# A change to a kernel

A Trainium2 kernel in Tile for eight cores. Each change is traced through the code before it is run; then its result is given, and at the end why.

## The inputs

From the reference program:

~~~python
kernel_name = 'mk_prb_d1_jaxref_r2_31404b'
~~~

The reference program's inputs, by name, type and shape, before any split over the cores:

~~~text
L0_attn_x: bfloat16 [4, 1024, 1024]
L0_attn_Wq: bfloat16 [1024, 1024]
L0_attn_Wv: bfloat16 [1024, 1024]
L0_attn_Wg: bfloat16 [1024, 1024]
L0_attn_Wo: bfloat16 [1024, 1024]
L0_attn_beta: bfloat16 [16]
L0_attn_ln_g: bfloat16 [1024]
L0_attn_ln_b: bfloat16 [1024]
L0_ffn_router_w: bfloat16 [64, 1024]
L0_ffn_w1: bfloat16 [64, 384, 1024]
L0_ffn_v1: bfloat16 [64, 384, 1024]
L0_ffn_w2: bfloat16 [64, 384, 1024]
~~~

## The kernel

This version passes the check below.

~~~python
from concourse import mybir
import concourse.bass as bass
from concourse.libnrt import PhysicalAddress, get_dma_mask_from_physical, logical_to_physical_core_id
BF = mybir.dt.bfloat16
F32 = mybir.dt.float32
I32 = mybir.dt.int32
U32 = mybir.dt.uint32
ALU = mybir.AluOpType
ACT = mybir.ActivationFunctionType
AX = mybir.AxisListType
GROUP = [list(range(8))]
D = 1024
NT = 512
NE = 64
EL = 8
F = 384
KB = 1024
SA = 192
SB = 320
CUT = 2 * SA
EARLY = 4 * CUT
def input_shard_spec():
    e = (("core_a", "core_b", "hbm"), None, None)
    return {"L0_ffn_w1": e, "L0_ffn_v1": e, "L0_ffn_w2": e}
def send_to_rank0(tc, cc, sends, sems):
    for arm in tc.SwitchCoreId([mybir.EngineType.Pool]):
        r = arm.logical % 8
        phys = [logical_to_physical_core_id(arm.logical - r + q, arm.node_id_4, trn_type="TRN2") for q in range(8)]
        masks = [get_dma_mask_from_physical(p, phys[0]) for p in phys]
        if r:
            pa = PhysicalAddress.from_phys(phys[0], node_id=arm.node_id_4)
            for sem, (_, parts) in zip(sems, sends):
                for land, src in parts:
                    cc.remote_dma(land[:, r, :], src, remote_sem=sem, pid=pa.pnc, routing_id=pa.rid,
                                  dma_engine_mask=masks[r])
        else:
            cc.wait_entry_barrier(synchronizes=[land for land, _ in sends])
            total = sum(bin(m).count("1") for m in masks[1:])
            for sem, (land, parts) in zip(sems, sends):
                cc.wait_inc(sem, total * len(parts), acquire=[land])
def kernel(tc, ins, outs):
    import contextlib
    nc = tc.nc
    out2d = outs[0].rearrange("b s d -> (b s) d")
    x2d = ins["L0_attn_x"].rearrange("b s d -> (b s) d")
    rw, w1, v1, w2 = (ins["L0_ffn_" + n] for n in ("router_w", "w1", "v1", "w2"))
    ET = mybir.EngineType
    dense = nc.dram_tensor("dense", [EARLY + 128, D], BF)
    sync_dep = mybir.DependencyInfo(mybir.DependencyClass.Sync, mybir.DependencyReason.DATA)
    def after(later, earlier):
        tc.add_manual_dep(later.ins, earlier.ins.name, sync_dep)
    loads = []
    def ld(dst, src, depth=2, transpose=False):
        i = (nc.sync.dma_start_transpose if transpose else nc.sync.dma_start)(dst, src)
        if depth and len(loads) >= depth:
            after(i, loads[-depth])
        loads.append(i)
        return i
    with contextlib.ExitStack() as st:
        big = st.enter_context(tc.sbuf_pool(name="big", bufs=1))
        cst = st.enter_context(tc.sbuf_pool(name="cst", bufs=1))
        tmp = st.enter_context(tc.sbuf_pool(name="tmp", bufs=2))
        psA = st.enter_context(tc.psum_pool(name="psA", bufs=4))
        psH = st.enter_context(tc.psum_pool(name="psH", bufs=2))
        st.enter_context(tc.manual_schedule(engines={ET.PE, ET.SP, ET.Pool, ET.DVE, ET.Activation}))
        def at(kb, shape, dt, name):
            return big.tile(shape, dt, name=name, offset=int(kb * KB))
        def ct(shape, dt, name):
            return cst.tile(shape, dt, name=name)
        def psa():
            return psA.tile([128, 512], F32, name="ps", tag="a")
        pid = nc.sync.partition_id()
        rowa = nc.sync.snap((pid // 2) * 1024 + (pid % 2) * SA)
        rowb = nc.sync.snap((pid // 2) * 1024 + CUT + (pid % 2) * SB)
        xtok = [at(104 + 2 * k, [128, D], BF, f"xtok{k}") for k in range(4)]
        ld(xtok[0][:], x2d[bass.ds(rowa, 128), :], depth=0)
        ld(xtok[1][0:64, :], x2d[bass.ds(rowa + 128, 64), :], depth=0)
        ld(xtok[1][64:128, :], x2d[bass.ds(rowb, 64), :], depth=0)
        ld(xtok[2][:], x2d[bass.ds(rowb + 64, 128), :], depth=0)
        ld(xtok[3][:], x2d[bass.ds(rowb + 192, 128), :], depth=0)
        rws = at(44, [64, D], BF, "rws")
        ld(rws[:], rw[:, :], depth=0)
        def load_w(n, kb, depth):
            t = at(kb, [128, 8, D], BF, "w" + n)
            i = [ld(t[:, 4 * hf:4 * hf + 4, :],
                    ins["L0_attn_W" + n][hf * 512:(hf + 1) * 512, :].rearrange("(c p) n -> p c n", p=128), depth)
                 for hf in range(2)]
            return t, i
        beta = ct([128, 8], BF, "beta")
        b2 = ins["L0_attn_beta"].rearrange("(c two) -> two c", two=2)
        for hh in range(2):
            ld(beta[hh * 64:(hh + 1) * 64, :], b2[hh:hh + 1, :].to_broadcast([64, 8]), depth=0)
        Wv, _ = load_w("v", 72, 0)
        Wg, _ = load_w("g", 88, 3)
        lngb = ct([128, 2, 8], BF, "lngb")
        for i, n in enumerate(("ln_g", "ln_b")):
            ld(lngb[:, i, :], ins["L0_attn_" + n].rearrange("(c p) -> p c", p=128), depth=3)
        zt = at(46, [128, 1024], BF, "zt")
        nc.vector.memset(zt[:], 0.0)
        ones = ct([128, 128], BF, "ones")
        nc.vector.memset(ones[:], 1.0)
        nhalf = ct([128, 1], F32, "nhalf")
        nc.vector.memset(nhalf[:], -0.5)
        mskb = ct([128, 2, NE], BF, "mskb")
        nc.vector.memset(mskb[:], 0.0)
        zflat = dense[:, :].rearrange("r d -> (r d)")
        zsize = [131072] * 13
        zoff = [sum(zsize[:i]) for i in range(len(zsize))]
        def zero(z, eng):
            n = zsize[z]
            return eng(zflat[zoff[z]:zoff[z] + n].rearrange("(p a f) -> p a f", p=128, f=1024),
                       zt[:].unsqueeze(1).to_broadcast([128, n // 131072, 1024]))
        warm = ct([128, 1], F32, "warm")
        nc.scalar.activation(warm[:], nhalf[:], ACT.Exp)
        pidg = nc.gpsimd.partition_id()
        ident = ct([128, 128], BF, "ident")
        nc.gpsimd.affine_select(out=ident[:], in_=ones[:], pattern=[[1, 128]], compare_op=ALU.is_equal, fill=0.0,
                                base=0, channel_multiplier=-1)
        tri = ct([128, 128], BF, "tri")
        nc.gpsimd.affine_select(out=tri[:], in_=ones[:], pattern=[[1, 128]], compare_op=ALU.is_gt, fill=0.0,
                                base=0, channel_multiplier=-1)
        iq = ct([128, 256], F32, "iq")
        nc.gpsimd.iota(iq[:], pattern=[[1, 256]], base=0, channel_multiplier=0, allow_small_or_imprecise_dtypes=True)
        ip = ct([128, 1], F32, "ip")
        nc.gpsimd.iota(ip[:], pattern=[[0, 1]], base=0, channel_multiplier=1, allow_small_or_imprecise_dtypes=True)
        RH = ct([128, EL, 68], BF, "RH")
        nc.gpsimd.tensor_copy(RH[:, :, 65], ip[:].to_broadcast([128, EL]))
        nc.gpsimd.memset(RH[:, :, 66:67], 1.0)
        rst = at(172, [128, EL, 32], F32, "rst")
        nc.gpsimd.memset(rst[:], 1.0)
        nc.gpsimd.memset(rst[:, :, 0:1], 0.0)
        ipi = ct([128, 1], I32, "ipi")
        nc.vector.tensor_copy(ipi[:], ip[:])
        plo = ct([128, 1], I32, "plo")
        nc.vector.tensor_single_scalar(plo[:], ipi[:], 7, op=ALU.bitwise_and)
        plf = ct([128, 1], F32, "plf")
        nc.vector.tensor_copy(plf[:], plo[:])
        jm = ct([128, 8], F32, "jm")
        nc.vector.tensor_scalar(jm[:], iq[:, :8], plf[:], None, op0=ALU.is_equal)
        phi = ct([128, 1], F32, "phi")
        nc.vector.tensor_tensor(phi[:], ip[:], plf[:], op=ALU.subtract)
        nc.vector.tensor_scalar(phi[:], phi[:], 0.125, 120.0, op0=ALU.mult, op1=ALU.add)
        selw = ct([128, 256], BF, "selw")
        nc.vector.tensor_scalar(selw[:], iq[:], phi[:], None, op0=ALU.is_equal)
        top = ct([128, 1], F32, "top")
        nc.vector.tensor_single_scalar(top[:], ip[:], 64.0, op=ALU.is_ge)
        sel1 = []
        for h in range(2):
            a, b = SA // 8 * h + 16, CUT // 8 + SB // 8 * h - 8
            nc.vector.tensor_single_scalar(phi[:], phi[:], float(a - (120 if h == 0 else SA // 8 * (h - 1) + 16)), op=ALU.add)
            ph_ = ct([128, 1], F32, f"ph{h}")
            nc.vector.scalar_tensor_tensor(ph_[:], top[:], float(b - a), phi[:], op0=ALU.mult, op1=ALU.add)
            sel1.append(ct([128, 128], BF, f"sel1{h}"))
            nc.vector.tensor_scalar(sel1[h][:], iq[:, :128], ph_[:], None, op0=ALU.is_equal)
        nc.vector.tensor_single_scalar(RH[:, :, 67], ip[:].to_broadcast([128, EL]), float(CUT // 8), op=ALU.is_ge)
        mv = ct([128, 4, 2], F32, "mv")
        rstd = ct([128, 4], F32, "rstd")
        xn = at(112, [128, 4, D], BF, "xn")
        xT = at(36, [128, 8, NT], BF, "xT")
        xnT = at(128, [128, 8, NT], BF, "xnT")
        rwT = ct([128, 8, NE], BF, "rwT")
        def transpose8(dst, src, copy, pool=None, tag="a"):
            pt = (pool or psA).tile([128, 8, 128], BF, name="pt" + tag, tag=tag)
            for c in range(8):
                nc.tensor.transpose(pt[:, c, :], src[:, c * 128:(c + 1) * 128], ident[:])
            copy(dst, pt[:])
        def raw_t(k):
            transpose8(xT[:, :, k * 128:(k + 1) * 128], xtok[k], nc.scalar.copy, psH, "hv"[k % 2])
        def norm_t(k, copy):
            transpose8(xnT[:, :, k * 128:(k + 1) * 128], xn[:, k, :], copy)
        def stats(k):
            stt = tmp.tile([128, 2, 6], F32, name="stt")
            for hf in range(2):
                nc.vector.bn_stats(stt[:, hf, :], xtok[k][:, hf * 512:(hf + 1) * 512])
            nc.vector.bn_aggr(mv[:, k, :], stt[:].rearrange("p a b -> p (a b)"))
            ve = tmp.tile([128, 1], F32, name="ve")
            nc.vector.tensor_scalar_add(ve[:], mv[:, k, 1:2], 1e-5)
            nc.gpsimd.tensor_tensor(rstd[:, k:k + 1], ve[:], nhalf[:, 0:1], op=ALU.pow)
        def normalise(k):
            nc.vector.tensor_scalar(xn[:, k, :], xtok[k][:], mv[:, k, 0:1], rstd[:, k:k + 1],
                                    op0=ALU.subtract, op1=ALU.mult)
        lam = ct([128, 8], F32, "lam")
        raw_t(0)
        stats(0)
        raw_t(1)
        stats(1)
        normalise(0)
        norm_t(0, nc.scalar.copy)
        raw_t(2)
        stats(2)
        normalise(1)
        norm_t(1, nc.scalar.copy)
        nc.scalar.activation(lam[:], beta[:], ACT.Exp, scale=-1.0)
        raw_t(3)
        stats(3)
        normalise(2)
        norm_t(2, nc.scalar.copy)
        normalise(3)
        norm_t(3, nc.vector.tensor_copy)
        pt = psA.tile([128, 8, 128], BF, name="pt", tag="a")
        for c in range(8):
            nc.tensor.transpose(pt[:, c, :NE], rws[:, c * 128:(c + 1) * 128], ident[:64, :64])
        nc.scalar.copy(rwT[:], pt[:, :, :NE])
        nc.vector.tensor_scalar_add(lam[:], lam[:], 1.0)
        nc.vector.reciprocal(lam[:], lam[:])
        lp32 = at(0, [128, 8, 256], F32, "lp32")
        nc.gpsimd.tensor_copy(lp32[:, :, 0], lam[:])
        w = 1
        while w < 256:
            nc.gpsimd.tensor_tensor(lp32[:, :, w:2 * w], lp32[:, :, 0:w],
                                    lp32[:, :, w - 1:w].to_broadcast([128, 8, w]), op=ALU.mult)
            w *= 2
        lampow = at(136, [128, 8, SB], BF, "lampow")
        lend = ct([128, 2, 8], F32, "lend")
        nc.gpsimd.tensor_copy(lend[:, 0, :], lp32[:, :, SA - 1])
        nc.gpsimd.tensor_tensor(lend[:, 1, :], lp32[:, :, 255], lp32[:, :, 63], op=ALU.mult)
        nc.gpsimd.tensor_tensor(lampow[:, :, 256:SB], lp32[:, :, 0:64],
                                lp32[:, :, 255:256].to_broadcast([128, 8, 64]), op=ALU.mult)
        y = at(141, [128, 8, NT], BF, "y")
        segs = ((0, SA), (SA, NT))
        vps = {}
        def v_mm(c, d0, d1):
            if c not in vps:
                vps[c] = psa()
            for d in range(d0, d1):
                nc.tensor.matmul(vps[c][:], lhsT=Wv[:, d, c * 128:(c + 1) * 128], rhs=xnT[:, d, :],
                                 start=d == 0, stop=d == 7)
        def scan(c):
            for a, z in segs:
                nc.vector.tensor_tensor_scan(y[:, c, a:z], lam[:, c:c + 1].to_broadcast([128, z - a]),
                                             vps[c][:, a:z], 0.0, op0=ALU.mult, op1=ALU.add)
        psr = psH.tile([128, 4, NE], F32, name="psr", tag="h")
        pss_ = psH.tile([128, 512], F32, name="pss_", tag="v")
        for c in range(2):
            v_mm(c, 0, 4)
        for c in range(8):
            nc.tensor.matmul(pss_[:, :NE], lhsT=ones[:], rhs=rwT[:, c, :], start=c == 0, stop=c == 7)
        srw = ct([128, NE], F32, "srw")
        nc.vector.tensor_copy(srw[:], pss_[:, :NE])
        for k in range(4):
            for c in range(8):
                nc.tensor.matmul(psr[:, k, :], lhsT=xT[:, c, k * 128:(k + 1) * 128], rhs=rwT[:, c, :],
                                 start=c == 0, stop=c == 7)
        for c in range(2):
            v_mm(c, 4, 8)
        for c in range(2, 4):
            v_mm(c, 0, 8)
        nm = ct([128, 4], F32, "nm")
        nc.vector.tensor_single_scalar(nm[:], mv[:, :, 0], -1.0, op=ALU.mult)
        lg = at(8, [128, 4, NE], F32, "lg")
        m8 = ct([128, 4, 8], F32, "m8")
        rep = at(9, [128, 4, NE], F32, "rep")
        msk = at(10, [128, 4, NE], F32, "msk")
        ex = at(11, [128, 4, NE], F32, "ex")
        bi = ct([128, 4], F32, "bi")
        sm = ct([128, 4], F32, "sm")
        for k in range(4):
            nc.vector.scalar_tensor_tensor(lg[:, k, :], srw[:], nm[:, k:k + 1], psr[:, k, :], op0=ALU.mult, op1=ALU.add)
        for k in range(4):
            nc.vector.max(m8[:, k, :], lg[:, k, :])
        nc.vector.scalar_tensor_tensor(bi[:], m8[:, :, 0], -1.0, rstd[:], op0=ALU.mult, op1=ALU.mult)
        for k in range(4):
            nc.scalar.activation(ex[:, k, :], lg[:, k, :], ACT.Exp, bias=bi[:, k:k + 1], scale=rstd[:, k:k + 1])
        for k in range(4):
            nc.vector.match_replace(rep[:, k, :], m8[:, k, :], lg[:, k, :], -3.0e38)
        nc.vector.tensor_tensor(msk[:], rep[:], lg[:], op=ALU.not_equal)
        nc.vector.tensor_tensor(ex[:], ex[:], msk[:], op=ALU.mult)
        nc.vector.tensor_reduce(sm[:], ex[:], axis=AX.X, op=ALU.add)
        nc.vector.reciprocal(sm[:], sm[:])
        for k in range(4):
            nc.vector.tensor_scalar(ex[:, k, :], ex[:, k, :], sm[:, k:k + 1], 1e-30, op0=ALU.mult, op1=ALU.max)
        Gs = ct([128, 8, 4, EL], BF, "Gs")
        nc.vector.tensor_tensor(Gs[:].rearrange("p s k e -> p k s e"), ex[:].rearrange("p k (s e) -> p k s e", s=8),
                                msk[:].rearrange("p k (s e) -> p k s e", s=8), op=ALU.mult)
        Gr = ct([128, 8, 4 * EL], BF, "Gr")
        with tc.collective(replica_groups=GROUP, shared_outs=[Gr[:]], sems=1) as cc:
            n = cc.remote_dma_broadcast_einops(Gr[:], Gs[:].rearrange("p s k e -> p s (k e)"), remote_sem=cc.sems[0],
                                               rearrange="R p S f -> S p R f")
            sent = cc.last_trigger
            cc.wait_inc(cc.sems[0], n, acquire=[Gr[:]])
        nc.scalar.copy(mskb[:, 0, :], msk[:, 0, :])
        nc.scalar.copy(mskb[0:64, 1, :], msk[0:64, 1, :])
        ew = {}
        def load_e(e, transposes=True, rest=True):
            o = (e % 4) * 18
            if rest:
                ew[e, 2] = at(o + 12, [128, 3, D], BF, f"w2s{e}")
                ld(ew[e, 2][:], w2[e].rearrange("(a p) d -> p a d", p=128))
            if transposes:
                for i, (kb, src) in enumerate(((o, w1), (o + 6, v1))):
                    ew[e, i] = at(kb, [128, 8, F], BF, f"w{i}T{e}")
                    ld(ew[e, i][:], src[e], transpose=True)
        for z in range(8):
            zero(z, lambda d, s_: ld(d, s_, 4))
        Wq, _ = load_w("q", 54, 3)
        for z in range(8, 13):
            zero(z, lambda d, s_: ld(d, s_, 4))
        load_e(0, transposes=False)
        load_e(1, transposes=False)
        gate = at(149, [128, 8, NT], BF, "gate")
        def gates(c):
            ps = psa()
            for d in range(8):
                nc.tensor.matmul(ps[:], lhsT=Wg[:, d, c * 128:(c + 1) * 128], rhs=xnT[:, d, :],
                                 start=d == 0, stop=d == 7)
            nc.scalar.activation(gate[:, c, :], ps[:], ACT.Silu)
        for c in range(8):
            scan(c)
            if c < 4:
                v_mm(c + 4, 0, 8)
        rg = at(48, [128, 8, 8, 32], BF, "rg")
        Grv = Gr[:].rearrange("p (b h) (k e) -> p k h b e", h=2, k=4)
        for j in range(8):
            o = [rg[:, h * 4:h * 4 + 4, j, :].rearrange("p k (b e) -> p k b e", b=4) for h in range(2)]
            for h in range(2):
                nc.scalar.activation(o[h], Grv[:, :, h, :, :], ACT.Copy, scale=jm[:, j:j + 1])
        nc.scalar.copy(lampow[:, :, 0:256], lp32[:])
        psG = psH.tile([128, 512], F32, name="psG", tag="h")
        for i, (h, k) in enumerate((h, k) for h in range(2) for k in range(4)):
            o = 120 - (SA // 8 * h if k == 0 else CUT // 8 + SB // 8 * h + 16 * k - 24)
            nc.tensor.matmul(psG[:, :256], lhsT=sel1[h][:] if k == 1 else selw[:, o:o + 128],
                             rhs=rg[:, h * 4 + k, :, :].rearrange("p j f -> p (j f)"), start=i == 0, stop=i == 7)
        ends = ct([128, 80], F32, "ends")
        nc.vector.tensor_copy(ends[:, 0:8], y[:, :, SA - 1])
        nc.vector.tensor_copy(ends[:, 8:16], y[:, :, NT - 1])
        ps = psa()
        for k in range(2):
            nc.tensor.matmul(ps[:, :NE], lhsT=ones[:], rhs=mskb[:, k, :], start=k == 0, stop=k == 1)
        nc.vector.tensor_copy(ends[:, 16:80], ps[:, :NE])
        eall = ct([128, 8, 80], F32, "eall")
        with tc.collective(replica_groups=GROUP, shared_outs=[eall[:]], sems=1) as cc:
            n = cc.remote_dma_broadcast_einops(eall[:], ends[:], remote_sem=cc.sems[0], repeat="R p f -> S p R f")
            cc.wait_inc(cc.sems[0], n, acquire=[eall[:]])
        Gt = at(52, [128, 32, EL], F32, "Gt")
        nc.vector.tensor_copy(Gt[:].rearrange("p j e -> p (j e)"), psG[:, :256])
        Ge = Gt[:].rearrange("p j e -> p e j")
        mk = at(53, [128, EL, 32], F32, "mk")
        nc.vector.tensor_single_scalar(mk[:], Ge, 0.0, op=ALU.is_gt)
        nc.scalar.copy(RH[:, :, 32:64], Ge)
        rel = at(171, [128, EL, 32], F32, "rel")
        nc.vector.tensor_tensor_scan(rel[:].rearrange("p e j -> p (e j)"), rst[:].rearrange("p e j -> p (e j)"),
                                     mk[:].rearrange("p e j -> p (e j)"), 0.0, op0=ALU.mult, op1=ALU.add)
        tot = ct([128, EL], BF, "tot")
        nc.vector.tensor_copy(tot[:], rel[:, :, 31])
        nc.scalar.copy(RH[:, :, 0:32], rel[:])
        gates(0)
        ps = psa()
        nc.tensor.matmul(ps[:, :EL], lhsT=tri[:], rhs=tot[:], start=True, stop=True)
        cpr = ct([128, EL], F32, "cpr")
        nc.vector.tensor_copy(cpr[:], ps[:, :EL])
        cin = ct([128, EL], F32, "cin")
        nc.vector.tensor_tensor(cin[:], cpr[:], tot[:], op=ALU.add)
        nc.vector.tensor_single_scalar(RH[:, :, 64], cpr[:], 200.0, op=ALU.min)
        ohb = at(8, [128, EL, 128], BF, "ohb")
        def onehot(e):
            oh = tmp.tile([128, 128], F32, name="oh")
            nc.vector.tensor_scalar(oh[:], iq[:, :128], cpr[:, e:e + 1], None, op0=ALU.is_ge)
            nc.vector.scalar_tensor_tensor(ohb[:, e, :], iq[:, :128], cin[:, e:e + 1], oh[:], op0=ALU.is_lt,
                                           op1=ALU.mult)
        slots = ct([128, EL, 68], F32, "slots")
        gates(1)
        for e in range(EL):
            onehot(e)
        gates(2)
        gates(3)
        for hf in range(2):
            ps = psa()
            for e4 in range(4):
                e = hf * 4 + e4
                nc.tensor.matmul(ps[:, e4 * 68:(e4 + 1) * 68], lhsT=ohb[:, e, :], rhs=RH[:, e, :], start=True, stop=True)
            nc.vector.tensor_copy(slots[:, hf * 4:hf * 4 + 4, :].rearrange("p e f -> p (e f)"), ps[:, :272])
        qr = ct([128, EL], F32, "qr")
        nc.vector.tensor_tensor(qr[:], ip[:].to_broadcast([128, EL]), slots[:, :, 64], op=ALU.subtract)
        le = at(169, [128, EL, 32], F32, "le")
        nc.vector.tensor_tensor(le[:], slots[:, :, 0:32], qr[:].unsqueeze(2).to_broadcast([128, EL, 32]), op=ALU.is_le)
        cnt = ct([128, EL], F32, "cnt")
        nc.vector.tensor_reduce(cnt[:], le[:], axis=AX.X, op=ALU.add)
        ci = ct([128, EL], I32, "ci")
        nc.vector.tensor_copy(ci[:], cnt[:])
        cb = ct([128, EL], I32, "cb")
        nc.vector.tensor_single_scalar(cb[:], ci[:], 3, op=ALU.bitwise_and)
        bfl = ct([128, EL], F32, "bfl")
        nc.vector.tensor_copy(bfl[:], cb[:])
        xr = ct([128, EL], F32, "xr")
        nc.vector.tensor_tensor(xr[:], cnt[:], bfl[:], op=ALU.subtract)
        nc.vector.tensor_single_scalar(xr[:], xr[:], 0.25, op=ALU.mult)
        nc.vector.scalar_tensor_tensor(xr[:], slots[:, :, 65], 8.0, xr[:], op0=ALU.mult, op1=ALU.add)
        nc.vector.scalar_tensor_tensor(xr[:], bfl[:], 1024.0, xr[:], op0=ALU.mult, op1=ALU.add)
        xi = ct([128, EL], U32, "xi")
        nc.vector.tensor_copy(xi[:], xr[:])
        xgr, xgT = {}, {}
        def gather(e):
            xgr[e] = at(112 + 2 * e, [128, D], BF, f"xg{e}")
            nc.gpsimd.indirect_dma_start(out=xgr[e][:], out_offset=None, in_=x2d,
                                         in_offset=bass.IndirectOffsetOnAxis(ap=xi[:, e:e + 1], axis=0))
        rs_ = {}
        def token_stats(e):
            xg = xgr[e]
            st6 = tmp.tile([128, 2, 6], F32, name="st6")
            for hf in range(2):
                nc.vector.bn_stats(st6[:, hf, :], xg[:, hf * 512:(hf + 1) * 512])
            mv2 = tmp.tile([128, 2], F32, name="mv2", bufs=4)
            nc.vector.bn_aggr(mv2[:], st6[:].rearrange("p a b -> p (a b)"))
            ve = tmp.tile([128, 1], F32, name="ve")
            nc.vector.tensor_scalar_add(ve[:], mv2[:, 1:2], 1e-5)
            rs = tmp.tile([128, 1], F32, name="rs", bufs=4)
            nc.gpsimd.tensor_tensor(rs[:], ve[:], nhalf[:, 0:1], op=ALU.pow)
            rs_[e] = (mv2, rs)
        def token_norm(e):
            xg, (mv2, rs) = xgr[e], rs_[e]
            nb = tmp.tile([128, 1], F32, name="nb")
            nc.vector.scalar_tensor_tensor(nb[:], mv2[:, 0:1], -1.0, rs[:], op0=ALU.mult, op1=ALU.mult)
            nc.scalar.activation(xg[:], xg[:], ACT.Identity, bias=nb[:], scale=rs[:])
        def token_t(e):
            xgT[e] = at(157 + 2 * e, [128, 8, 128], BF, f"xgT{e}")
            transpose8(xgT[e][:], xgr[e], nc.scalar.copy)
        bsel = ct([128, 2, 16], F32, "bsel")
        par = nc.gpsimd.snap((pidg // 2) * 2)
        nc.gpsimd.tensor_copy(bsel[:], eall[:, bass.ds(par, 2), 0:16])
        hf_ = ct([128, 1], F32, "hf_")
        nc.gpsimd.tensor_copy(hf_[:], iq[:, bass.ds(pidg % 2, 1)])
        for e in range(EL):
            gather(e)
        S = [bsel[:, 0, 0:8]]
        for g, (cc_, o) in enumerate(((1, 0), (0, 8))):
            t = ct([128, 8], F32, f"S{g}")
            nc.vector.tensor_tensor(t[:], lend[:, g, :], S[-1], op=ALU.mult)
            nc.vector.tensor_tensor(t[:], t[:], bsel[:, cc_, o:o + 8], op=ALU.add)
            S.append(t[:])
        cry = ct([128, 2, 8], F32, "cry")
        nc.vector.tensor_scalar(cry[:, 0, :], S[0], hf_[:], None, op0=ALU.mult)
        dS = ct([128, 8], F32, "dS")
        nc.vector.tensor_tensor(dS[:], S[2], S[1], op=ALU.subtract)
        nc.vector.scalar_tensor_tensor(cry[:, 1, :], dS[:], hf_[:], S[1], op0=ALU.mult, op1=ALU.add)
        def carry(c):
            for g, (a, z) in enumerate(segs):
                nc.vector.scalar_tensor_tensor(y[:, c, a:z], lampow[:, c, 0:z - a], cry[:, g, c:c + 1], y[:, c, a:z],
                                               op0=ALU.mult, op1=ALU.add)
        for c in range(4, 8):
            gates(c)
        for c in range(8):
            carry(c)
        ye, hT = {}, {}
        def hidden(e):
            ph = psH.tile([128, 512], F32, name="ph", tag="h")
            pv = psH.tile([128, 512], F32, name="pv", tag="v")
            for i, pt in enumerate((ph, pv)):
                for a in range(3):
                    for d in range(8):
                        nc.tensor.matmul(pt[:, a * 128:(a + 1) * 128], lhsT=ew[e, i][:, d, a * 128:(a + 1) * 128],
                                         rhs=xgT[e][:, d, :], start=d == 0, stop=d == 7)
            sl = tmp.tile([128, F], BF, name="sl")
            nc.scalar.activation(sl[:], ph[:, :F], ACT.Silu)
            hT[e] = tmp.tile([128, F], BF, name="hT")
            nc.vector.tensor_tensor(hT[e][:], pv[:, :F], sl[:], op=ALU.mult)
        load_e(0, rest=False)
        load_e(1, rest=False)
        load_e(2)
        Wo, _ = load_w("o", 72, 2)
        pss = psH.tile([128, 512], F32, name="pss", tag="h")
        psq = psH.tile([128, 512], F32, name="psq", tag="v")
        y2s = {}
        acc = [at(173 + 2 * i, [128, NT], F32, f"acc{i}") for i in range(2)]
        accb = [at(177 + i, [128, NT], BF, f"accb{i}") for i in range(2)]
        def sums(c):
            for i, (t, p) in enumerate(((y[:, c, :], pss), (y2s[c][:], psq))):
                if c in (1, 2, 3, 4, 5):
                    nc.gpsimd.tensor_tensor(acc[i][:], (y[:, 0, :], y2s[0][:])[i] if c == 1 else acc[i][:], t, op=ALU.add)
                if c == 5:
                    nc.gpsimd.tensor_copy(accb[i][:], acc[i][:])
                if c > 5:
                    nc.tensor.matmul(p[:], lhsT=ones[:], rhs=t, start=c == 6, stop=False)
                if c == 7:
                    nc.tensor.matmul(p[:], lhsT=ones[:], rhs=accb[i][:], start=False, stop=True)
        for c in range(8):
            ps = psa()
            for d in range(8):
                nc.tensor.matmul(ps[:], lhsT=Wq[:, d, c * 128:(c + 1) * 128], rhs=xnT[:, d, :],
                                 start=d == 0, stop=d == 7)
            nc.vector.tensor_tensor(y[:, c, :], ps[:], y[:, c, :], op=ALU.mult)
            y2s[c] = tmp.tile([128, NT], BF, name="y2", tag="t3", bufs=3)
            nc.scalar.activation(y2s[c][:], y[:, c, :], ACT.Square)
            token_stats(c)
            if c >= 2:
                token_norm(c - 2)
            if c >= 1:
                sums(c - 1)
            if 4 <= c:
                token_t(c - 4)
            if c == 3:
                le2 = at(170, [128, EL, 32], F32, "le2")
                qr1 = ct([128, EL], F32, "qr1")
                nc.vector.tensor_scalar_add(qr1[:], qr[:], 1.0)
                nc.vector.tensor_tensor(le2[:], slots[:, :, 0:32], qr1[:].unsqueeze(2).to_broadcast([128, EL, 32]),
                                        op=ALU.is_equal)
                nc.vector.tensor_tensor(le2[:], le2[:], slots[:, :, 32:64], op=ALU.mult)
                wsl = ct([128, EL], F32, "wsl")
                nc.vector.tensor_reduce(wsl[:], le2[:], axis=AX.X, op=ALU.add)
                nc.vector.tensor_tensor(wsl[:], wsl[:], slots[:, :, 66], op=ALU.mult)
                late = ct([128, EL], F32, "late")
                nc.vector.tensor_tensor(late[:], slots[:, :, 66], slots[:, :, 67], op=ALU.mult)
                early = ct([128, EL], F32, "early")
                nc.vector.tensor_tensor(early[:], slots[:, :, 66], late[:], op=ALU.subtract)
                def dest(valid, width, base, spare, name):
                    sp = ct([128, 1], F32, name + "s")
                    nc.vector.tensor_scalar_add(sp[:], ip[:], float(spare))
                    dr = ct([128, EL], F32, name + "f")
                    nc.vector.scalar_tensor_tensor(dr[:], bfl[:], float(width - 1024), xr[:], op0=ALU.mult, op1=ALU.add)
                    nc.vector.tensor_scalar(dr[:], dr[:], sp[:], float(base), op0=ALU.subtract, op1=ALU.subtract)
                    nc.vector.tensor_tensor(dr[:], dr[:], valid[:], op=ALU.mult)
                    nc.vector.tensor_scalar(dr[:], dr[:], sp[:], None, op0=ALU.add)
                    di = ct([128, EL], U32, name)
                    nc.vector.tensor_copy(di[:], dr[:])
                    return di
                di = dest(early, CUT, 0, EARLY, "di")
        sums(7)
        lng = ct([128, 2, 8], F32, "lng")
        nc.vector.tensor_copy(lng[:], lngb[:])
        mean = at(173, [128, NT], F32, "mean")
        nc.vector.tensor_single_scalar(mean[:], pss[:], 1.0 / D, op=ALU.mult)
        meanb = at(138, [128, NT], BF, "meanb")
        nc.scalar.copy(meanb[:], mean[:])
        m2 = at(175, [128, NT], F32, "m2")
        nc.vector.tensor_tensor(m2[:], mean[:], mean[:], op=ALU.mult)
        R = at(136, [128, NT], F32, "R")
        nc.vector.scalar_tensor_tensor(R[:], psq[:], 1.0 / D, m2[:], op0=ALU.mult, op1=ALU.subtract)
        nc.vector.tensor_scalar(R[:], R[:], 0.0, 1e-5, op0=ALU.max, op1=ALU.add)
        nc.scalar.activation(R[:], R[:], ACT.Sqrt)
        hidden(0)
        token_norm(6)
        nc.vector.reciprocal(R[:], R[:])
        token_norm(7)
        def apply_ln(c0):
            t3 = {}
            for c in (c0, c0 + 1):
                t1 = at(139 + c % 2, [128, NT], BF, f"t1{c}")
                nc.vector.tensor_tensor(t1[:], y[:, c, :], meanb[:], op=ALU.subtract)
                nc.vector.tensor_tensor(t1[:], t1[:], R[:], op=ALU.mult)
                t3[c] = tmp.tile([128, NT], BF, name="t3", tag="t3", bufs=3)
                nc.scalar.activation(t3[c][:], t1[:], ACT.Identity, bias=lng[:, 1, c:c + 1], scale=lng[:, 0, c:c + 1])
            for c in (c0, c0 + 1):
                nc.vector.tensor_tensor(y[:, c, :], t3[c][:], gate[:, c, :], op=ALU.mult)
        def output(e):
            ye[e] = at(157 + 2 * e, [128, D], BF, f"ye{e}")
            for n in range(2):
                ps = psa()
                for a in range(3):
                    nc.tensor.matmul(ps[:], lhsT=hT[e][:, a * 128:(a + 1) * 128],
                                     rhs=ew[e, 2][:, a, n * 512:(n + 1) * 512], start=a == 0, stop=a == 2)
                nc.scalar.activation(ye[e][:, n * 512:(n + 1) * 512], ps[:], ACT.Copy, scale=wsl[:, e:e + 1])
            nc.gpsimd.indirect_dma_start(out=dense[:, :],
                                         out_offset=bass.IndirectOffsetOnAxis(ap=di[:, e:e + 1], axis=0),
                                         in_=ye[e][:], in_offset=None, compute_op=ALU.add)
        ot = at(112, [128, 4, D], BF, "ot")
        def project(k, n, stop=True):
            ps = psa()
            for d in range(8):
                nc.tensor.matmul(ps[:], lhsT=y[:, d, k * 128:(k + 1) * 128], rhs=Wo[:, d, n * 512:(n + 1) * 512],
                                 start=d == 0, stop=stop and d == 7)
            return ps
        def add_to(k, n, ps, other, rows=128):
            nc.vector.tensor_tensor(ot[:rows, k, n * 512:(n + 1) * 512], ps[:rows, :],
                                    other[:rows, n * 512:(n + 1) * 512], op=ALU.add)
        def load_t(e):
            o = (e % 4) * 18
            for i, (kb, src) in enumerate(((o, w1), (o + 6, v1))):
                ew[e, i] = at(kb, [128, 8, F], BF, f"w{i}T{e}")
                ld(ew[e, i][:], src[e], transpose=True)
        def load_2(e):
            ew[e, 2] = at((e % 4) * 18 + 12, [128, 3, D], BF, f"w2s{e}")
            ld(ew[e, 2][:], w2[e].rearrange("(a p) d -> p a d", p=128))
        def project_to(k):
            for n in range(2):
                add_to(k, n, project(k, n), xtok[k])
        load_t(3)
        load_2(3)
        for e in range(1, EL):
            hidden(e)
            if e <= 4:
                token_t(e + 3)
            if e == 6:
                la2 = at(88, [128, 8, D], BF, "la2")
                la3 = at(120, [128, 8, D], BF, "la3")
                la1 = at(149, [128, 8, 512], BF, "la1")
                issued0 = ct([128, 2], BF, "issued0")
                for i in range(2):
                    nc.gpsimd.tensor_copy(issued0[:, i:i + 1], ew[7, i][:, 0, 0:1])
                with tc.collective(replica_groups=GROUP, shared_outs=[la2[:], la3[:]], sems=2, stream="to0",
                                   alternate_barrier_sems=True) as cc:
                    send_to_rank0(tc, cc, [(la2[:], [(la2, ot[:, 2, :])]), (la3[:], [(la3, ot[:, 3, :])])],
                                  cc.sems)
            output(e - 1)
            if e + 3 < EL:
                load_t(e + 3)
                for i in {4: (4,), 5: (5,), 7: (6, 7)}.get(e + 3, ()):
                    load_2(i)
            if e <= 2:
                apply_ln(4 * e - 4)
                apply_ln(4 * e - 2)
            if e in (3, 4):
                project_to(e - 1)
        output(7)
        HD = D // 2
        mo = [at(0, [128, 8, HD], BF, "mo0"), at(8, [128, 8, HD], BF, "mo1"), at(18, [64, 8, D], BF, "mo2")]
        with tc.collective(replica_groups=GROUP, shared_outs=[m[:] for m in mo], sems=3) as cc:
            dv = dense[0:EARLY, :].rearrange("(s r) d -> s r d", s=8)
            for i, (a, z, c0, c1) in enumerate(((0, 128, 0, HD), (0, 128, HD, D), (128, SA, 0, D))):
                n = cc.remote_dma_broadcast_einops(mo[i][:], dv[:, a:z, c0:c1], remote_sem=cc.sems[i],
                                                   rearrange="R S p d -> S p R d")
                cc.wait_inc(cc.sems[i], n, acquire=[mo[i][:]])
        writes = []
        def write(dst, src):
            i = nc.sync.dma_start(dst, src, cond=(pid == 0))
            if len(writes) >= 2:
                after(i, writes[-2])
            writes.append(i)
        def write_ranks(row0, rows, la, own, c0=0, c1=D):
            write(out2d[row0:row0 + rows, c0:c1], own)
            o4 = outs[0].rearrange("b s d -> s b d")
            step = SA if row0 < CUT else SB
            write(o4[row0:row0 + rows, 1:, c0:c1], la[:, 2::2, :])
            write(o4[row0 + step:row0 + step + rows, :, c0:c1], la[:, 1::2, :])
        write_ranks(CUT + 64, 128, la2, ot[:, 2, :])
        write_ranks(CUT + 192, 128, la3, ot[:, 3, :])
        project_to(1)
        lb = [at(36, [128, 8, HD], BF, "lb0"), at(44, [128, 8, HD], BF, "lb1"), at(52, [128, 8, HD], BF, "lb2")]
        with tc.collective(replica_groups=GROUP, shared_outs=[la1[:]] + [l[:] for l in lb], sems=4, stream="to0",
                           alternate_barrier_sems=True) as cc:
            def halves(la, p0):
                return [(la[64 * n:64 * n + 64], ot[p0:p0 + 64, 1, HD * n:HD * n + HD]) for n in range(2)]
            send_to_rank0(tc, cc, [(la1[:], halves(la1, 64))], cc.sems[0:1])
            p0s = [project(0, n, stop=False) for n in range(2)]
            for n in range(2):
                for r in range(8):
                    nc.tensor.matmul(p0s[n][:], lhsT=ident[:], rhs=mo[n][:, r, :], start=False, stop=r == 7)
                add_to(0, n, p0s[n], xtok[0])
                send_to_rank0(tc, cc, [(lb[n][:], [(lb[n], ot[:, 0, HD * n:HD * n + HD])])], cc.sems[1 + n:2 + n])
            for n in range(2):
                ps = psa()
                for r in range(8):
                    nc.tensor.matmul(ps[0:64, :], lhsT=ident[0:64, 0:64], rhs=mo[2][:, r, n * 512:(n + 1) * 512],
                                     start=r == 0, stop=r == 7)
                add_to(1, n, ps, ot[:, 1, :], rows=64)
            send_to_rank0(tc, cc, [(lb[2][:], halves(lb[2], 0))], cc.sems[3:4])
        for n in range(2):
            write_ranks(CUT, 64, la1[64 * n:64 * n + 64], ot[64:128, 1, n * HD:n * HD + HD], n * HD, n * HD + HD)
        for n in range(2):
            write_ranks(0, 128, lb[n], ot[:, 0, n * HD:n * HD + HD], n * HD, n * HD + HD)
        for n in range(2):
            write_ranks(128, 64, lb[2][64 * n:64 * n + 64], ot[0:64, 1, n * HD:n * HD + HD], n * HD, n * HD + HD)
~~~

## The check

Each version is built for the chip and then run in the instruction-level simulator with its race detector on. The run must end, and the outputs must be finite and agree with the reference within bounds. A version can fail by a data race, a semaphore race, a deadlock, NaN or inf, wrong values, a read of memory that it has not written, or a refusal by the build. The simulator fills memory that was never written with NaN and refuses most reads of bytes that still belong to an earlier tile. Tile gives a tile its slot at its first write; tiles of one tag take their slots in the order in which the code first writes them, while other ready work may be reordered; a deadlock over slots is found when the kernel is built.

## Change 1, to the kernel above

~~~diff
--- before.py
+++ after.py
@@ -419,8 +419,6 @@
         nc.gpsimd.tensor_copy(bsel[:], eall[:, bass.ds(par, 2), 0:16])
         hf_ = ct([128, 1], F32, "hf_")
         nc.gpsimd.tensor_copy(hf_[:], iq[:, bass.ds(pidg % 2, 1)])
-        for e in range(EL):
-            gather(e)
         S = [bsel[:, 0, 0:8]]
         for g, (cc_, o) in enumerate(((1, 0), (0, 8))):
             t = ct([128, 8], F32, f"S{g}")
@@ -432,14 +430,18 @@
         dS = ct([128, 8], F32, "dS")
         nc.vector.tensor_tensor(dS[:], S[2], S[1], op=ALU.subtract)
         nc.vector.scalar_tensor_tensor(cry[:, 1, :], dS[:], hf_[:], S[1], op0=ALU.mult, op1=ALU.add)
-        def carry(c):
+        def carry(c, eng):
             for g, (a, z) in enumerate(segs):
-                nc.vector.scalar_tensor_tensor(y[:, c, a:z], lampow[:, c, 0:z - a], cry[:, g, c:c + 1], y[:, c, a:z],
-                                               op0=ALU.mult, op1=ALU.add)
+                eng.scalar_tensor_tensor(y[:, c, a:z], lampow[:, c, 0:z - a], cry[:, g, c:c + 1], y[:, c, a:z],
+                                         op0=ALU.mult, op1=ALU.add)
         for c in range(4, 8):
             gates(c)
-        for c in range(8):
-            carry(c)
+        for c in range(5):
+            carry(c, nc.vector)
+        for e in range(EL):
+            gather(e)
+        for c in range(5, 8):
+            carry(c, nc.gpsimd)
         ye, hT = {}, {}
         def hidden(e):
             ph = psH.tile([128, 512], F32, name="ph", tag="h")
@@ -487,33 +489,32 @@
                 sums(c - 1)
             if 4 <= c:
                 token_t(c - 4)
-            if c == 3:
-                le2 = at(170, [128, EL, 32], F32, "le2")
-                qr1 = ct([128, EL], F32, "qr1")
-                nc.vector.tensor_scalar_add(qr1[:], qr[:], 1.0)
-                nc.vector.tensor_tensor(le2[:], slots[:, :, 0:32], qr1[:].unsqueeze(2).to_broadcast([128, EL, 32]),
-                                        op=ALU.is_equal)
-                nc.vector.tensor_tensor(le2[:], le2[:], slots[:, :, 32:64], op=ALU.mult)
-                wsl = ct([128, EL], F32, "wsl")
-                nc.vector.tensor_reduce(wsl[:], le2[:], axis=AX.X, op=ALU.add)
-                nc.vector.tensor_tensor(wsl[:], wsl[:], slots[:, :, 66], op=ALU.mult)
-                late = ct([128, EL], F32, "late")
-                nc.vector.tensor_tensor(late[:], slots[:, :, 66], slots[:, :, 67], op=ALU.mult)
-                early = ct([128, EL], F32, "early")
-                nc.vector.tensor_tensor(early[:], slots[:, :, 66], late[:], op=ALU.subtract)
-                def dest(valid, width, base, spare, name):
-                    sp = ct([128, 1], F32, name + "s")
-                    nc.vector.tensor_scalar_add(sp[:], ip[:], float(spare))
-                    dr = ct([128, EL], F32, name + "f")
-                    nc.vector.scalar_tensor_tensor(dr[:], bfl[:], float(width - 1024), xr[:], op0=ALU.mult, op1=ALU.add)
-                    nc.vector.tensor_scalar(dr[:], dr[:], sp[:], float(base), op0=ALU.subtract, op1=ALU.subtract)
-                    nc.vector.tensor_tensor(dr[:], dr[:], valid[:], op=ALU.mult)
-                    nc.vector.tensor_scalar(dr[:], dr[:], sp[:], None, op0=ALU.add)
-                    di = ct([128, EL], U32, name)
-                    nc.vector.tensor_copy(di[:], dr[:])
-                    return di
-                di = dest(early, CUT, 0, EARLY, "di")
         sums(7)
+        le2 = at(170, [128, EL, 32], F32, "le2")
+        qr1 = ct([128, EL], F32, "qr1")
+        nc.vector.tensor_scalar_add(qr1[:], qr[:], 1.0)
+        nc.vector.tensor_tensor(le2[:], slots[:, :, 0:32], qr1[:].unsqueeze(2).to_broadcast([128, EL, 32]),
+                                op=ALU.is_equal)
+        nc.vector.tensor_tensor(le2[:], le2[:], slots[:, :, 32:64], op=ALU.mult)
+        wsl = ct([128, EL], F32, "wsl")
+        nc.vector.tensor_reduce(wsl[:], le2[:], axis=AX.X, op=ALU.add)
+        nc.vector.tensor_tensor(wsl[:], wsl[:], slots[:, :, 66], op=ALU.mult)
+        late = ct([128, EL], F32, "late")
+        nc.vector.tensor_tensor(late[:], slots[:, :, 66], slots[:, :, 67], op=ALU.mult)
+        early = ct([128, EL], F32, "early")
+        nc.vector.tensor_tensor(early[:], slots[:, :, 66], late[:], op=ALU.subtract)
+        def dest(valid, width, base, spare, name):
+            sp = ct([128, 1], F32, name + "s")
+            nc.vector.tensor_scalar_add(sp[:], ip[:], float(spare))
+            dr = ct([128, EL], F32, name + "f")
+            nc.vector.scalar_tensor_tensor(dr[:], bfl[:], float(width - 1024), xr[:], op0=ALU.mult, op1=ALU.add)
+            nc.vector.tensor_scalar(dr[:], dr[:], sp[:], float(base), op0=ALU.subtract, op1=ALU.subtract)
+            nc.vector.tensor_tensor(dr[:], dr[:], valid[:], op=ALU.mult)
+            nc.vector.tensor_scalar(dr[:], dr[:], sp[:], None, op0=ALU.add)
+            di = ct([128, EL], U32, name)
+            nc.vector.tensor_copy(di[:], dr[:])
+            return di
+        di = dest(early, CUT, 0, EARLY, "di")
         lng = ct([128, 2, 8], F32, "lng")
         nc.vector.tensor_copy(lng[:], lngb[:])
         mean = at(173, [128, NT], F32, "mean")
@@ -572,47 +573,73 @@
         def project_to(k):
             for n in range(2):
                 add_to(k, n, project(k, n), xtok[k])
+        la2 = at(88, [128, 8, D], BF, "la2")
+        la3 = at(120, [128, 8, D], BF, "la3")
+        issued0 = ct([128, 2], BF, "issued0")
+        def send_second():
+            for i in range(2):
+                nc.gpsimd.tensor_copy(issued0[:, i:i + 1], ew[7, i][:, 0, 0:1])
+            with tc.collective(replica_groups=GROUP, shared_outs=[la2[:], la3[:]], sems=2, stream="to0",
+                               alternate_barrier_sems=True) as cc:
+                send_to_rank0(tc, cc, [(la2[:], [(la2, ot[:, 2, :])]), (la3[:], [(la3, ot[:, 3, :])])], cc.sems)
         load_t(3)
         load_2(3)
-        for e in range(1, EL):
+        for e in range(1, EL - 1):
             hidden(e)
             if e <= 4:
                 token_t(e + 3)
-            if e == 6:
-                la2 = at(88, [128, 8, D], BF, "la2")
-                la3 = at(120, [128, 8, D], BF, "la3")
-                la1 = at(149, [128, 8, 512], BF, "la1")
-                issued0 = ct([128, 2], BF, "issued0")
-                for i in range(2):
-                    nc.gpsimd.tensor_copy(issued0[:, i:i + 1], ew[7, i][:, 0, 0:1])
-                with tc.collective(replica_groups=GROUP, shared_outs=[la2[:], la3[:]], sems=2, stream="to0",
-                                   alternate_barrier_sems=True) as cc:
-                    send_to_rank0(tc, cc, [(la2[:], [(la2, ot[:, 2, :])]), (la3[:], [(la3, ot[:, 3, :])])],
-                                  cc.sems)
-            output(e - 1)
             if e + 3 < EL:
                 load_t(e + 3)
                 for i in {4: (4,), 5: (5,), 7: (6, 7)}.get(e + 3, ()):
                     load_2(i)
+            if e == 5:
+                send_second()
+            output(e - 1)
             if e <= 2:
                 apply_ln(4 * e - 4)
                 apply_ln(4 * e - 2)
-            if e in (3, 4):
-                project_to(e - 1)
-        output(7)
+            if e == 4:
+                for k in (2, 3):
+                    project_to(k)
+        output(5)
+        add_to(1, 0, project(1, 0), xtok[1])
+        output(6)
         HD = D // 2
-        mo = [at(0, [128, 8, HD], BF, "mo0"), at(8, [128, 8, HD], BF, "mo1"), at(18, [64, 8, D], BF, "mo2")]
-        with tc.collective(replica_groups=GROUP, shared_outs=[m[:] for m in mo], sems=3) as cc:
-            dv = dense[0:EARLY, :].rearrange("(s r) d -> s r d", s=8)
-            for i, (a, z, c0, c1) in enumerate(((0, 128, 0, HD), (0, 128, HD, D), (128, SA, 0, D))):
-                n = cc.remote_dma_broadcast_einops(mo[i][:], dv[:, a:z, c0:c1], remote_sem=cc.sems[i],
-                                                   rearrange="R S p d -> S p R d")
+        la1 = at(149, [128, 8, HD], BF, "la1")
+        mo = [at(8 * i, [128, 8, HD], BF, f"mo{i}") for i in range(3)]
+        lb = [at(24, [128, 8, HD], BF, "lb0"), at(36, [128, 8, HD], BF, "lb1"), at(44, [128, 8, HD], BF, "lb2")]
+        dv = dense[0:EARLY, :].rearrange("(s r) d -> s r d", s=8)
+        def halves(la, p0):
+            return [(la[64 * n:64 * n + 64], ot[p0:p0 + 64, 1, HD * n:HD * n + HD]) for n in range(2)]
+        with tc.collective(replica_groups=GROUP, shared_outs=[t[:] for t in (la1, *mo, *lb)], sems=7) as cc:
+            hidden(7)
+            add_to(1, 1, project(1, 1), xtok[1])
+            output(7)
+            for i in range(3):
+                parts = [(slice(0, 128), 0, HD * i, 0)] if i < 2 else [(slice(64 * n, 64 * n + 64), 128, HD * n, 0) for n in range(2)]
+                n = sum(cc.remote_dma_broadcast_einops(
+                    mo[i][p, :, :], dv[:, r0:r0 + p.stop - p.start, c0:c0 + HD], remote_sem=cc.sems[i],
+                    rearrange="R S p d -> S p R d") for p, r0, c0, _ in parts)
                 cc.wait_inc(cc.sems[i], n, acquire=[mo[i][:]])
+            send_to_rank0(tc, cc, [(la1[:], halves(la1, 64))], cc.sems[3:4])
+            p0s = [project(0, n, stop=False) for n in range(2)]
+            for n in range(2):
+                for r in range(8):
+                    nc.tensor.matmul(p0s[n][:], lhsT=ident[:], rhs=mo[n][:, r, :], start=False, stop=r == 7)
+                add_to(0, n, p0s[n], xtok[0])
+                send_to_rank0(tc, cc, [(lb[n][:], [(lb[n], ot[:, 0, HD * n:HD * n + HD])])], cc.sems[4 + n:5 + n])
+            for n in range(2):
+                ps = psa()
+                for r in range(8):
+                    nc.tensor.matmul(ps[0:64, :], lhsT=ident[64 * n:64 * n + 64, 64 * n:64 * n + 64],
+                                     rhs=mo[2][64 * n:64 * n + 64, r, :], start=r == 0, stop=r == 7)
+                add_to(1, n, ps, ot[:, 1, :], rows=64)
+            send_to_rank0(tc, cc, [(lb[2][:], halves(lb[2], 0))], cc.sems[6:7])
         writes = []
         def write(dst, src):
             i = nc.sync.dma_start(dst, src, cond=(pid == 0))
-            if len(writes) >= 2:
-                after(i, writes[-2])
+            if len(writes) >= 3:
+                after(i, writes[-3])
             writes.append(i)
         def write_ranks(row0, rows, la, own, c0=0, c1=D):
             write(out2d[row0:row0 + rows, c0:c1], own)
@@ -620,28 +647,10 @@
             step = SA if row0 < CUT else SB
             write(o4[row0:row0 + rows, 1:, c0:c1], la[:, 2::2, :])
             write(o4[row0 + step:row0 + step + rows, :, c0:c1], la[:, 1::2, :])
-        write_ranks(CUT + 64, 128, la2, ot[:, 2, :])
-        write_ranks(CUT + 192, 128, la3, ot[:, 3, :])
-        project_to(1)
-        lb = [at(36, [128, 8, HD], BF, "lb0"), at(44, [128, 8, HD], BF, "lb1"), at(52, [128, 8, HD], BF, "lb2")]
-        with tc.collective(replica_groups=GROUP, shared_outs=[la1[:]] + [l[:] for l in lb], sems=4, stream="to0",
-                           alternate_barrier_sems=True) as cc:
-            def halves(la, p0):
-                return [(la[64 * n:64 * n + 64], ot[p0:p0 + 64, 1, HD * n:HD * n + HD]) for n in range(2)]
-            send_to_rank0(tc, cc, [(la1[:], halves(la1, 64))], cc.sems[0:1])
-            p0s = [project(0, n, stop=False) for n in range(2)]
-            for n in range(2):
-                for r in range(8):
-                    nc.tensor.matmul(p0s[n][:], lhsT=ident[:], rhs=mo[n][:, r, :], start=False, stop=r == 7)
-                add_to(0, n, p0s[n], xtok[0])
-                send_to_rank0(tc, cc, [(lb[n][:], [(lb[n], ot[:, 0, HD * n:HD * n + HD])])], cc.sems[1 + n:2 + n])
-            for n in range(2):
-                ps = psa()
-                for r in range(8):
-                    nc.tensor.matmul(ps[0:64, :], lhsT=ident[0:64, 0:64], rhs=mo[2][:, r, n * 512:(n + 1) * 512],
-                                     start=r == 0, stop=r == 7)
-                add_to(1, n, ps, ot[:, 1, :], rows=64)
-            send_to_rank0(tc, cc, [(lb[2][:], halves(lb[2], 0))], cc.sems[3:4])
+        for k, la in ((2, la2), (3, la3)):
+            for c in range(8):
+                row = (c // 2) * 1024 + CUT + (c % 2) * SB + 64 + 128 * (k - 2)
+                write(out2d[row:row + 128, :], la[:, c, :] if c else ot[:, k, :])
         for n in range(2):
             write_ranks(CUT, 64, la1[64 * n:64 * n + 64], ot[64:128, 1, n * HD:n * HD + HD], n * HD, n * HD + HD)
         for n in range(2):
~~~

### Trace

1. The hunks, in order.
 - Hunk 1: the eight `gather(e)` calls leave their place before `S`.
 - Hunk 2: `carry(c, eng)`; c=0..4 on `nc.vector`, then the gathers, then c=5..7 on `nc.gpsimd`. Touches `y`, `lampow`, `cry`, `xgr`.
 - Hunk 3: the `le2`/`wsl`/`di` block moves from `c == 3` to after `sums(7)`.
 - Hunk 4: `la2`, `la3`, `issued0` are named early; `send_second()` runs at e=5; the loop becomes `range(1, EL - 1)`; loads come before `output(e - 1)`; `project_to(2)` and `(3)` both run at e=4; after the loop come `output(5)`, half of `project(1)`, `output(6)`; one collective with `sems=7` holds `hidden(7)`, `output(7)`, the `mo` broadcasts and the sends; `mo2` is [128, 8, 512]; write depth is 3.
 - Hunk 5: the `la2`/`la3` writes become eight row blocks each; the old last collective goes.

2. Gathers and carries. Pool order is `bsel`, `hf_`, gathers 0..7, carries 5..7. Gather e fills 112+2e KiB, so 112..128. `xn` held 112..120 and its last read is `norm_t(3)`, far earlier; `xnT` starts at 128. `xi` is written long before. Is the Pool carry legal? `y`, `lampow` and `cry` are SBUF tiles, so the Trainium skill's ban on GpSimd touching PSUM is not met. It does not say whether GpSimd lacks this opcode; that stays a small doubt. `cry` comes from VectorE, and Tile places that wait. `y[:, 5, :]` is next used by the Wq product on VectorE, which Tile orders after the Pool write. `lampow` (136..141) is next overlaid by `meanb` (138) and `R` (136), whose inputs follow every product and so every carry. Closed except for the opcode.

3. The moved block. `le2` is 8·32·4 = 1024 bytes at 170. Who else uses 170? `xgT[6]` at 169..171, written by `token_t(6)` at e=3. The c loop only reaches `token_t(3)` at c=7 (163..165). `le2` is last read by the `wsl` reduce, still before the expert loop. First readers of `wsl` and `di` are in `output(0)`, at e=1, after the block. Inputs `slots`, `qr`, `bfl`, `xr` are unmodified. Closed.

4. Load order. At e=1: `hidden(1)`, `load_t(4)`, `load_2(4)`, then `output(0)`. `load_t(4)` fills 0..12, whose old tiles were read by `hidden(0)`. `load_2(4)` fills 12..18, which is `w2s0`, read by the later `output(0)`. Does this cycle? The SP load waits for the release of `w2s0`; `output(0)` needs `hT[0]`, `w2s0`, `wsl`, `di`, none of which waits behind that load. e=2: `load_2(5)` likewise waits for `output(1)`. e=4: `load_2(6)` replaces `w2s2`, already read at e=3; `load_2(7)` at 66..72 waits for `output(3)` in the same trip. `load_t(7)` precedes it on SP, so `issued0` at e=5 can complete. Per engine there is no cycle; how the builder treats a first write placed before the old tile's last read is not printed beyond the slot rule.

5. `send_second` at e=5. `ew[7, i]` exists since e=4. `ot[:, 2, :]` and `ot[:, 3, :]` are written at e=4 by `project_to`, from `y` finished by `apply_ln` at e=1 and 2 (c0 = 0, 2, 4, 6). `ot` at 112..120 overlays `xg0..3`, read by `token_t` up to c=7. `la3` (120..136) overlays `xg4..7`, last read by `token_t(7)` at e=4, and `xnT`, last read by Wq. `la2` (88..104) overlays `Wg`. The Trainium skill warns of crossbar transposes in flight with remote writes; `ew[7, i][:, 0, 0:1]` is read on Pool before the sends, so the last transposes have landed. Closed.

6. The loop counted by hand. `EL - 1` is 7, so e = 1, 2, 3, 4, 5, 6. `output(e - 1)` has no condition:
 - e=1 runs `output(0)`;
 - e=4 runs `output(3)`;
 - e=5 runs `output(4)`;
 - e=6 runs `output(5)`.
 Then the straight code runs `output(5)`, `output(6)`, and inside the collective `output(7)`. Expert slot 5 is emitted twice.

7. Does the second `output(5)` have an effect? It makes a new `ye[5]` at 167, fills it from `hT[5]` and `ew[5, 2]`, and issues the scatter with `compute_op=ALU.add` into `dense` at `di[:, 5:6]`. Could its inputs be stale? `hT` has two slots: `hT[5]` and `hT[6]` are both live, and `hidden(7)` is later, so it reads the right values. `w2s5` at 30..36 is not overlaid until `lb0`, 24..32, in the final collective. So the same finite rows are computed again. Is the first copy removed? Zeroing happens once, before the experts. Tile orders the two accumulates on `dense`, so the row becomes the sum with expert 5 counted twice. On eight cores that is eight of the 64 experts. Neither `wsl` nor `di` changes between the calls, so nothing cancels it. No slot deadlock follows: the old `ye5` is freed by its own scatter.

8. Final collective. `mo` occupies 0..24 over `ew` of experts 4 and 5; `lb0` 24..32 over expert 5; `lb1` 36..44 and `lb2` 44..52 over expert 6. All those reads finish by `output(6)`, before the collective opens; `hidden(7)` and `output(7)` use 54..72. `la1` at 149 covers `gate`, last read by `apply_ln`. Semaphores: `mo` takes 0..2, `la1` 3, `lb` 4, 5, 6: seven in all. `mo2` gets rows 128..192, columns 512n, on partitions 64n. The matmul pairs `ident[64n.., 64n..]` with `mo[2][64n..]`: same start partition, K=64, output rows 0..63. Correct. The broadcasts read `dense` after `output(7)`. Closed.

9. Writes. For k=2, c=3 the row is 1024+384+320+64 = 1792; the old code puts rank 3 at batch 1, row 448+320 = 768, which is 1792. c=0 uses `ot`, so the unwritten `la[:, 0, :]` is not read. Closed.

10. Weighing. The certain fault is step 6: `output(5)` runs twice and its result is accumulated, on any schedule. `mo` carries the doubled sums into output rows through `p0s` and `add_to(1, …)`. The values stay finite. The remaining doubts are the Pool opcode, the slot inversion of step 4, and whether the bounds are loose enough to hide an extra gated contribution in the rows that receive one. The forecast is wrong values.

Verdict before the run: it gives wrong values (chance of passing: 14 in 100).

### Result

The version was refused by the build.

~~~text
ValueError: I-783: Engine Pool is invalid for TensorScalarPtr instruction. Must be DVE. A scalar_tensor_tensor runs only on the Vector engine (DVE), and the compiler refuses the program. Use nc.vector.scalar_tensor_tensor
~~~

## Trying a fix

The message names a `scalar_tensor_tensor`, built as TensorScalarPtr, on engine Pool; it runs only on DVE. Step 2 left this opcode as a doubt. The line that brings it about is `carry(c, nc.gpsimd)` for c = 5, 6, 7: `carry` calls `eng.scalar_tensor_tensor` for both segments. All other calls of that instruction name `nc.vector`. A repair that keeps all of the carry on Pool has to compute `lampow * cry + y` in instructions that Pool has. Two `tensor_tensor` calls, a multiply into an F32 scratch tile and an add into `y`, keep the three carries on Pool, which moving them to `nc.vector` would not. A second fault lies behind the refusal, as step 6 counted: the loop ends with `output(5)` at e = 6 and the next line repeats it, accumulating expert 5 twice. That repeat goes.

~~~diff
--- before.py
+++ after.py
@@ -441,6 +441,10 @@
         for e in range(EL):
             gather(e)
+        cm = at(173, [128, SB], F32, "cm")
         for c in range(5, 8):
-            carry(c, nc.gpsimd)
+            for g, (a, z) in enumerate(segs):
+                nc.gpsimd.tensor_tensor(cm[:, 0:z - a], lampow[:, c, 0:z - a],
+                                        cry[:, g, c:c + 1].to_broadcast([128, z - a]), op=ALU.mult)
+                nc.gpsimd.tensor_tensor(y[:, c, a:z], cm[:, 0:z - a], y[:, c, a:z], op=ALU.add)
         ye, hT = {}, {}
         def hidden(e):
@@ -602,5 +606,4 @@
                 for k in (2, 3):
                     project_to(k)
-        output(5)
         add_to(1, 0, project(1, 0), xtok[1])
         output(6)
~~~

Pool then runs only `tensor_tensor`, with a broadcast operand as in the `lp32` loop, and the product stays F32 before the add. `cm` takes 1280 bytes at 173 KiB, free until `acc[0]` is first written there later, so Tile orders the two. Each expert is now emitted once. The remaining risks are the merged collective with seven semaphores, the loads placed before `output(e - 1)`, and mixed dtypes in the Pool multiply. A pass is somewhat more likely than not. Chance of passing: 66 in 100.

The patched version passed the check.

The run confirms that the build takes the two Pool `tensor_tensor` calls and that the outputs meet the bounds; the patched version was not run on a chip. The patch cures the fault for the check and keeps the three carries on Pool. It gives up the single instruction per segment, and all three carries share the scratch `cm`. `carry(c, nc.vector)` was another place to mend. Dropping `output(5)` was not tested alone.

## Why change 1 failed

The rule comes from the message: a `scalar_tensor_tensor` builds only for the Vector engine, wherever its operands lie. Before the change `carry` named `nc.vector` in its body, which protected these lines; the parameter `eng` removed that.

The repeated `output(5)` is a separate fault of values, which the refusal does not report. A scatter with `compute_op=ALU.add` must be issued once per expert, because `dense` is zeroed only once, before the experts.

On a chip. The build refuses this version, so no program exists and nothing reaches a chip.

The trace in hindsight. Step 2 went wrong. It asked whether the Pool carry is legal, tested only the memory of the operands, and left the opcode as "a small doubt". Step 10 then ranked that doubt below a fault of values, although a refusal by the build comes before any values exist.

The printed code gave a hint. Each Pool computation in the passing kernel is a `tensor_tensor`, copy, memset, iota or `affine_select`; `rstd` is even formed on Pool as a `tensor_tensor` with `pow`. No `scalar_tensor_tensor` appears there, while many stand on `nc.vector`.

Steps 6 and 7 counted correctly: `range(1, EL - 1)` ends with `output(5)` at e=6, and the straight code after the loop calls it again. No run shows that counting expert 5 twice would have failed the bounds.

To carry over. When a change moves a call to another engine through a parameter such as `eng`, check the opcode against that engine as well as the memory of its operands: `scalar_tensor_tensor` builds only on the Vector engine.
